# A change to a kernel

A Trainium2 kernel in Tile for eight cores. Each change is traced through the code before it is run; then its result is given, and at the end why.

## The inputs

From the reference program:

~~~python
kernel_name = 'mk_flamingo_gated_d1_seqx_r8_472787'
~~~

The reference program's inputs, by name, type and shape, before any split over the cores:

~~~text
x: bfloat16 [16, 128, 256]
fside_S2_0: bfloat16 [128]
ctx_2048: bfloat16 [16, 128, 256]
g_xattn: bfloat16 [1]
g_ffn: bfloat16 [1]
L0_xattn_k: bfloat16 [16, 256]
L0_ffn_Wr: bfloat16 [256, 8]
L0_ffn_We: bfloat16 [8, 256, 256]
L0_ffn_be: bfloat16 [8, 256]
~~~

## The kernel

This version passes the check below.

~~~python
import contextlib
from concourse import mybir
import concourse.bass as bass
from concourse.kernels.custom_comms.operand import DstId, remote_transfer
from concourse.libnrt import PhysicalAddress, get_dma_mask_from_physical, logical_to_physical_core_id
BF = mybir.dt.bfloat16
F32 = mybir.dt.float32
ALU = mybir.AluOpType
ACTF = mybir.ActivationFunctionType
ENG = mybir.EngineType
CORES = ("core_a", "core_b", "hbm")
P = 128
BIG = 3.0e38
def input_shard_spec():
    return {
        "x": (None, CORES, None),
        "ctx_2048": (None, CORES, None),
        "fside_S2_0": (CORES,),
        "L0_xattn_k": (CORES, None),
    }
def _phys(arm, rank):
    chip0 = arm.logical % 128 - arm.logical % 8
    return logical_to_physical_core_id(chip0 + rank, arm.node_id_4, trn_type="TRN2")
def _send_to_root(tc, cc, sem, land, res):
    for arm in tc.SwitchCoreId([ENG.Pool]):
        rank = arm.logical % 8
        root = _phys(arm, 0)
        mask = get_dma_mask_from_physical(arm.pa.phys, root)
        eng = [e for e in range(16) if mask >> e & 1]
        n = len(eng) // 8
        pnc = PhysicalAddress.from_phys(root).pnc
        cc.remote_dma_fused([
            remote_transfer(
                dst_ids=[DstId(rid=arm.pa.rid, pnc=pnc)],
                dma_engine_mask=sum(1 << e for e in eng[n * j:n * j + n]),
                remote_sem=sem.sem,
                src=res[16 * j:16 * j + 16, :],
                dst=land[16 * rank:16 * rank + 16, j, :],
            )
            for j in range(8)
        ])
        if rank == 0:
            total = 0
            for r in range(8):
                m = get_dma_mask_from_physical(_phys(arm, r), root)
                total += 8 * (m.bit_count() // 8)
            cc.wait_inc(sem, total, acquire=[land[:]])
def _store_root(tc, out, t, land):
    nc = tc.nc
    for arm in tc.SwitchCoreId([ENG.SP]):
        if arm.logical % 8 == 0:
            dst = out[:, :, :].rearrange("(t b) (r j) l -> t r b (j l)", t=2, j=8)[t]
            nc.sync.dma_start(out=dst, in_=land[:].rearrange("p j l -> p (j l)"))
def kernel(tc, ins, outs):
    nc = tc.nc
    x, ctx = ins["x"], ins["ctx_2048"]
    fs, kk = ins["fside_S2_0"], ins["L0_xattn_k"]
    gx, gf = ins["g_xattn"], ins["g_ffn"]
    Wr, We, be = ins["L0_ffn_Wr"], ins["L0_ffn_We"], ins["L0_ffn_be"]
    out = outs[0]
    R = range(2)
    PE, DVE, ACT, POOL = nc.tensor, nc.vector, nc.scalar, nc.gpsimd
    with contextlib.ExitStack() as es:
        sb = es.enter_context(tc.sbuf_pool(name="sb", bufs=1))
        ps = es.enter_context(tc.psum_pool(name="ps", bufs=1))
        def t_(name, shape, dt=BF):
            return sb.tile(shape, dt, name=name)
        def two(name, shape, dt=BF):
            return [t_(f"{name}{t}", shape, dt) for t in R]
        def misc(name, shape, dt=F32):
            return ps.tile(shape, dt, name=name, tag="misc", bufs=2)
        def bank(name, shape, dt=F32):
            return ps.tile(shape, dt, name=name, tag="y", bufs=4)
        es.enter_context(tc.manual_schedule(engines={ENG.PE, ENG.DVE, ENG.Activation, ENG.Pool, ENG.SP}))
        ident = t_("ident", [P, P])
        POOL.memset(ident[:], 0.0)
        POOL.affine_select(out=ident[:], in_=ident[:], compare_op=ALU.not_equal, fill=1.0, base=0, pattern=[[-1, P]], channel_multiplier=1)
        x_sb = t_("x_sb", [P, 2, 256])
        c_sb = t_("c_sb", [P, 2, 256])
        kpad = t_("kpad", [1, 2, 384])
        Tm = t_("Tm", [P, 640])
        g_sb = t_("g_sb", [P, 2])
        skip = t_("skip", [P, 1])
        wr_sb = t_("wr_sb", [P, 2, 8])
        be_sb = t_("be_sb", [8, 256])
        we_sb = [t_(f"we_sb{h}", [P, 2, 4, 256]) for h in R]
        DVE.memset(kpad[:, :, 0:128], 0.0)
        nc.sync.dma_start(out=x_sb[:], in_=x.rearrange("(t b) d l -> (b d) t l", t=2))
        ACT.dma_start(out=kpad[:, :, 128:384], in_=kk[:, :].unsqueeze(0))
        nc.sync.dma_start(out=c_sb[:], in_=ctx.rearrange("(t b) d l -> (b d) t l", t=2))
        ACT.preload_act_table(ACTF.Sigmoid)
        POOL.dma_start(out=g_sb[:, 0:1], in_=gx[:].unsqueeze(0).to_broadcast([P, 1]))
        POOL.dma_start(out=skip[:], in_=fs[:].unsqueeze(0).unsqueeze(2).to_broadcast([8, 16, 1]))
        POOL.dma_start(out=g_sb[:, 1:2], in_=gf[:].unsqueeze(0).to_broadcast([P, 1]))
        s = kpad[:, 0, 128:384]
        nc.sync.dma_start(out=Tm[:], in_=bass.AP(tensor=s.tensor, offset=s.offset, ap=[s.ap[0], [-1, P], [1, 640]]))
        nc.sync.dma_start(out=wr_sb[:], in_=Wr.rearrange("(c p) e -> p c e", p=P))
        for h in R:
            for c in R:
                nc.sync.dma_start(out=we_sb[h][:, c], in_=We[4 * h:4 * h + 4, 128 * c:128 * c + 128, :].rearrange("e p f -> p e f"))
        nc.sync.dma_start(out=be_sb[:], in_=be[:, :])
        land = two("land", [P, 8, 256])
        cc = es.enter_context(tc.collective(replica_groups=[list(range(8))], shared_outs=[l[:] for l in land], sems=2))
        warm = t_("warm", [P, 512])
        DVE.memset(warm[:], 0.0)
        eps = t_("eps", [P, 2], F32)
        mhalf = t_("mhalf", [P, 2], F32)
        DVE.memset(eps[:], 1e-5)
        DVE.memset(mhalf[:], -0.5)
        mx = two("mx", [P, 8], F32)
        for t in R:
            DVE.memset(mx[t][:], BIG)
        off = t_("off", [P, P])
        DVE.memset(off[:], -1.0 / 256)
        perm = t_("perm", [P, 8, 2, 8])
        DVE.tensor_copy(out=perm[:], in_=ident[:].rearrange("p (b h i) -> p i h b", h=2, i=8))
        permf = perm[:].rearrange("p i h b -> p (i h b)")
        cen = t_("cen", [P, P])
        DVE.tensor_scalar(out=cen[:], in0=ident[:], scalar1=-1.0 / 256, scalar2=None, op0=ALU.add)
        mr = t_("mr", [P, 16], F32)
        blk = t_("blk", [P, 16, 8])
        DVE.tensor_reduce(out=mr[:], in_=ident[:].rearrange("p (g i) -> p g i", i=8), axis=mybir.AxisListType.X, op=ALU.add)
        DVE.tensor_copy(out=blk[:], in_=mr[:].unsqueeze(2).to_broadcast([P, 16, 8]))
        junk = misc("junk", [P, 512])
        def filler(n, cols=512):
            for _ in range(n):
                PE.matmul(junk[:, 0:cols], lhsT=warm[:, 0:128], rhs=warm[:, 0:cols], start=True, stop=True)
        st = two("st", [P, 6], F32)
        mv1, ve1, rs1, rt1, sr1 = two("mv1", [P, 2], F32), *(two(n, [P, 1], F32) for n in ("ve1", "rs1", "rt1", "sr1"))
        xT, vT, cT, csT = (two(n, [P, 2, P]) for n in ("xT", "vT", "cT", "csT"))
        permr = two("permr", [P, P])
        xm, w, rc = (two(n, [P, 256]) for n in ("xm", "w", "rc"))
        kv = two("kv", [P, 2, 8, 8, 2, 8])
        prod = two("prod", [P, 2, 8, 8, 2, 8])
        tg = t_("tg", [P, 2], F32)
        tghn = t_("tghn", [P, 1], F32)
        bs = two("bs", [P, P])
        def stats1(t):
            DVE.bn_stats(out=st[t][:], in_=x_sb[:, t])
        def aggr1(t):
            DVE.bn_aggr(out=mv1[t][:], in_=st[t][:])
            DVE.tensor_scalar(out=ve1[t][:], in0=mv1[t][:, 1:2], scalar1=1e-5, scalar2=None, op0=ALU.add)
        def rstd1(t):
            POOL.tensor_tensor(out=rs1[t][:], in0=ve1[t][:], in1=mhalf[:, 0:1], op=ALU.pow)
            POOL.tensor_tensor(out=rt1[t][:], in0=rs1[t][:], in1=tg[:, 0:1], op=ALU.mult)
            POOL.tensor_tensor(out=permr[t][:], in0=permf, in1=rt1[t][:].to_broadcast([P, P]), op=ALU.mult)
        def perm_T(name, src, dst, copy, pool=bank, rhs=None):
            p = pool(name, [P, 2, P])
            for c in R:
                PE.matmul(p[:, c, :], lhsT=src[:, 128 * c:128 * c + 128], rhs=permf if rhs is None else rhs, start=True, stop=True)
            copy(out=dst[:], in_=p[:])
        def center(t, copy):
            p = bank(f"cenp{t}", [P, 2, P])
            for c in R:
                PE.matmul(p[:, c, :], lhsT=cen[:] if c == 0 else off[:], rhs=xT[t][:, 0, :], start=True, stop=False)
                PE.matmul(p[:, c, :], lhsT=off[:] if c == 0 else cen[:], rhs=xT[t][:, 1, :], start=False, stop=True)
            copy(out=vT[t][:], in_=p[:])
        def v4(a, c):
            return a[:, c].rearrange("p (i g) -> p i g", i=8)
        def v5(a, c):
            return a[:, c].rearrange("p (i h b) -> p i h b", i=8, h=2)
        def make_kv(eng, t, c):
            sh = [P, 8, 8, 16]
            eng.tensor_tensor(out=kv[t][:, c].rearrange("p i j h b -> p i j (h b)"), in0=v4(vT[t], c).unsqueeze(2).to_broadcast(sh),
                              in1=v4(cT[t], c).unsqueeze(1).to_broadcast(sh), op=ALU.mult)
        def conv(t, c, h):
            y = bank(f"y{t}{c}{h}", [P, 64, 8])
            def rhs(cc_):
                return kv[t][:, cc_, :, :, h, :].rearrange("p i j b -> p (i j) b")
            PE.matmul(y[:], lhsT=Tm[:, 384 * h:384 * h + 128], rhs=rhs(c), start=True, stop=(c == 0))
            if c == 1:
                PE.matmul(y[:], lhsT=Tm[:, 384 * h + 128:384 * h + 256], rhs=rhs(0), start=False, stop=True)
            return y
        def make_prod(t, c, h, y):
            DVE.tensor_tensor(out=prod[t][:, c, :, :, h, :], in0=y[:].rearrange("p (i j) b -> p i j b", i=8),
                              in1=v5(csT[t], c)[:, :, h, :].unsqueeze(2).to_broadcast([P, 8, 8, 8]), op=ALU.mult)
        def evac(t, c, h, y):
            ys = t_(f"ys{t}{c}{h}", [P, 64, 8])
            ACT.copy(out=ys[:], in_=y[:])
            return ys
        at = [ps.tile([P, 256], F32, name=f"at{t}") for t in R]
        def at_x(t):
            PE.matmul(at[t][:], lhsT=permf, rhs=x_sb[:, t], start=True, stop=False, skip_group_check=True)
        def at_skip(t):
            PE.matmul(at[t][:], lhsT=permf, rhs=rc[t][:], start=False, stop=False, skip_group_check=True)
        def at_sum(t, c):
            for i in range(8):
                PE.matmul(at[t][:, 128 * c:128 * c + 128], lhsT=prod[t][:, c, i].rearrange("p j h b -> p (j h b)"), rhs=ident[:],
                          start=False, stop=(c == 1 and i == 7), skip_group_check=True)
        def skip_v(t):
            POOL.tensor_tensor(out=xm[t][:], in0=x_sb[:, t], in1=mv1[t][:, 0:1].to_broadcast([P, 256]), op=ALU.subtract)
            POOL.tensor_tensor(out=w[t][:], in0=xm[t][:], in1=c_sb[:, t], op=ALU.mult)
            POOL.tensor_tensor(out=sr1[t][:], in0=skip[:], in1=rt1[t][:], op=ALU.mult)
            POOL.tensor_tensor(out=bs[t][:], in0=blk[:].rearrange("p g i -> p (g i)"), in1=sr1[t][:].to_broadcast([P, P]), op=ALU.mult)
        def skip_mm(t):
            sk = misc(f"sk{t}", [P, 256])
            PE.matmul(sk[:], lhsT=bs[t][:], rhs=w[t][:], start=True, stop=True)
            sks = t_(f"sks{t}", [P, 256])
            ACT.copy(out=sks[:], in_=sk[:])
            POOL.tensor_tensor(out=rc[t][:], in0=sks[:], in1=c_sb[:, t], op=ALU.mult)
        mv2, xc, xcT = two("mv2", [P, 2], F32), two("xc", [P, 256]), two("xcT", [P, 2, P])
        ve2, r0, r2 = (two(n, [P, 1], F32) for n in ("ve2", "r0", "r2"))
        wrn = t_("wrn", [P, 2, 8])
        fy, lgp = [[None] * 4 for _ in R], [None] * 2
        gate, gb = two("gate", [P, 8], F32), two("gb", [P, 8])
        def ffn_norm(t):
            DVE.bn_stats(out=st[t][:], in_=at[t][:])
            DVE.bn_aggr(out=mv2[t][:], in_=st[t][:])
            DVE.tensor_scalar(out=ve2[t][:], in0=mv2[t][:, 1:2], scalar1=1e-5, scalar2=0.25, op0=ALU.add, op1=ALU.mult)
            POOL.tensor_tensor(out=r0[t][:], in0=ve2[t][:], in1=mhalf[:, 0:1], op=ALU.pow)
            POOL.tensor_tensor(out=r2[t][:], in0=r0[t][:], in1=tghn[:], op=ALU.mult)
        def ffn_xc(t):
            ACT.activation(out=xc[t][:], in_=at[t][:], func=ACTF.Identity, bias=mv2[t][:, 0:1], scale=-1.0)
        def ffn_T(t):
            p = misc(f"xcTp{t}", [P, 2, P], BF)
            for c in R:
                PE.transpose(p[:, c, :], xc[t][:, 128 * c:128 * c + 128], ident[:])
            ACT.copy(out=xcT[t][:], in_=p[:])
        def ffn_lg(t):
            lgp[t] = misc(f"lg{t}", [P, 8])
            for c in R:
                PE.matmul(lgp[t][:], lhsT=xcT[t][:, c, :], rhs=wrn[:, c, :], start=(c == 0), stop=(c == 1))
        def ffn_mm(t, q):
            y = bank(f"f{t}{q}", [P, 2, 256])
            for c in R:
                PE.matmul(y[:].rearrange("p e f -> p (e f)"), lhsT=xcT[t][:, c, :],
                          rhs=we_sb[q // 2][:, c, 2 * (q % 2):2 * (q % 2) + 2].rearrange("p e f -> p (e f)"), start=(c == 0), stop=(c == 1))
            fy[t][q] = y
        def router(t):
            lg = lgp[t]
            m8, hs, d, sg, lr, mk, gm = (t_(f"{n}{t}", s, F32) for n, s in
                                         (("m8", [P, 8]), ("hs", [P, 1]), ("d", [P, 8]), ("sg", [P, 8]), ("lr", [P, 8]), ("mk", [P, 8]), ("gm", [P, 8])))
            DVE.max(out=m8[:], in_=lg[:])
            DVE.tensor_scalar(out=hs[:], in0=m8[:, 0:1], scalar1=m8[:, 1:2], scalar2=-0.5, op0=ALU.add, op1=ALU.mult)
            DVE.tensor_copy(out=mx[t][:, 0:2], in_=m8[:, 0:2])
            DVE.tensor_scalar(out=d[:], in0=lg[:], scalar1=hs[:], scalar2=None, op0=ALU.add)
            ACT.activation(out=sg[:], in_=d[:], func=ACTF.Sigmoid, scale=r0[t][:])
            DVE.match_replace(out=lr[:], in_to_replace=mx[t][:], in_values=lg[:], imm_value=3.2e38)
            DVE.tensor_scalar(out=mk[:], in0=lr[:], scalar1=3.1e38, scalar2=r2[t][:], op0=ALU.is_ge, op1=ALU.mult)
            DVE.tensor_tensor(out=gate[t][:], in0=mk[:], in1=sg[:], op=ALU.mult)
            POOL.tensor_scalar(out=gm[:], in0=lr[:], scalar1=3.1e38, scalar2=tg[:, 1:2], op0=ALU.is_ge, op1=ALU.mult)
            POOL.tensor_tensor(out=gb[t][:], in0=gm[:], in1=sg[:], op=ALU.mult)
        res, z, gT = two("res", [P, 256]), two("z", [P, 8, 256]), two("gT", [8, P])
        def z_act(t, e):
            ACT.activation(out=z[t][:, e], in_=fy[t][e // 2][:, e % 2], func=ACTF.Copy, scale=gate[t][:, e:e + 1])
        def z_dve(t, q):
            DVE.tensor_tensor(out=z[t][:, 2 * q:2 * q + 2], in0=fy[t][q][:], in1=gate[t][:, 2 * q:2 * q + 2].unsqueeze(2).to_broadcast([P, 2, 256]), op=ALU.mult)
        def bias_T(t):
            p = misc(f"gtp{t}", [8, P], BF)
            PE.transpose(p[:], gb[t][:], ident[:])
            DVE.tensor_copy(out=gT[t][:], in_=p[:])
            PE.matmul(at[t][:], lhsT=gT[t][:], rhs=be_sb[:], start=False, stop=False, skip_group_check=True)
        def comb(t, es_, last=None):
            for e in es_:
                PE.matmul(at[t][:], lhsT=ident[:], rhs=z[t][:, e], start=False, stop=(e == last), skip_group_check=True)
        filler(4)
        stats1(0)
        perm_T("xTp0", x_sb[:, 0], xT[0], ACT.copy)
        perm_T("xTp1", x_sb[:, 1], xT[1], DVE.tensor_copy)
        aggr1(0)
        ACT.activation(out=tg[:], in_=g_sb[:], func=ACTF.Tanh)
        rstd1(0)
        center(0, ACT.copy)
        stats1(1)
        aggr1(1)
        rstd1(1)
        perm_T("cTp0", c_sb[:, 0], cT[0], DVE.tensor_copy)
        center(1, ACT.copy)
        perm_T("cTp1", c_sb[:, 1], cT[1], ACT.copy)
        make_kv(DVE, 0, 0)
        perm_T("csTp0", c_sb[:, 0], csT[0], ACT.copy, misc, permr[0][:])
        make_kv(DVE, 0, 1)
        make_kv(POOL, 1, 1)
        DVE.tensor_scalar(out=tghn[:], in0=tg[:, 1:2], scalar1=-0.5, scalar2=None, op0=ALU.mult)
        make_kv(DVE, 1, 0)
        y = {}
        for h in R:
            y[0, 0, h] = conv(0, 0, h)
        perm_T("csTp1", c_sb[:, 1], csT[1], ACT.copy, misc, permr[1][:])
        for h in R:
            y[0, 1, h] = conv(0, 1, h)
        at_x(0)
        at_x(1)
        skip_v(0)
        skip_v(1)
        def prods(t, c):
            ys = evac(t, c, 1, y[t, c, 1])
            make_prod(t, c, 0, y[t, c, 0])
            make_prod(t, c, 1, ys)
        prods(0, 0)
        prods(0, 1)
        DVE.tensor_scalar(out=wrn[:], in0=wr_sb[:], scalar1=-1.0, scalar2=None, op0=ALU.mult)
        for h in R:
            y[1, 0, h] = conv(1, 0, h)
        at_sum(0, 0)
        for h in R:
            y[1, 1, h] = conv(1, 1, h)
        skip_mm(0)
        at_sum(0, 1)
        at_skip(0)
        prods(1, 0)
        ffn_norm(0)
        ffn_xc(0)
        prods(1, 1)
        ffn_T(0)
        skip_mm(1)
        at_sum(1, 0)
        ffn_lg(0)
        ffn_mm(0, 0)
        at_sum(1, 1)
        at_skip(1)
        ffn_mm(0, 1)
        router(0)
        ffn_norm(1)
        for q in (2, 3):
            ffn_mm(0, q)
        z_dve(0, 0)
        z_act(0, 2)
        ffn_xc(1)
        z_act(0, 3)
        ffn_T(1)
        z_act(0, 4)
        bias_T(0)
        ffn_lg(1)
        comb(0, (0, 1, 2, 3, 4))
        router(1)
        for e in range(5, 8):
            z_act(0, e)
        for q in range(2):
            ffn_mm(1, q)
        comb(0, (5, 6, 7), 7)
        ACT.copy(out=res[0][:], in_=at[0][:])
        for q in range(2, 4):
            ffn_mm(1, q)
        _send_to_root(tc, cc, cc.sems[0], land[0], res[0])
        _store_root(tc, out, 0, land[0])
        for q in R:
            z_dve(1, q)
        for e in range(4, 8):
            z_act(1, e)
        bias_T(1)
        comb(1, (0, 1, 4, 5, 2, 3, 6, 7), 7)
        ACT.copy(out=res[1][:], in_=at[1][:])
        _send_to_root(tc, cc, cc.sems[1], land[1], res[1])
        _store_root(tc, out, 1, land[1])
~~~

## The check

Each version is built for the chip and then run in the instruction-level simulator with its race detector on. The run must end, and the outputs must be finite and agree with the reference within bounds. A version can fail by a data race, a semaphore race, a deadlock, NaN or inf, wrong values, a read of memory that it has not written, or a refusal by the build. The simulator fills memory that was never written with NaN and refuses most reads of bytes that still belong to an earlier tile. Tile gives a tile its slot at its first write; tiles of one tag take their slots in the order in which the code first writes them, while other ready work may be reordered; a deadlock over slots is found when the kernel is built.

## Change 1, to the kernel above

~~~diff
--- before.py
+++ after.py
@@ -187,17 +187,20 @@
             for i in range(8):
                 PE.matmul(at[t][:, 128 * c:128 * c + 128], lhsT=prod[t][:, c, i].rearrange("p j h b -> p (j h b)"), rhs=ident[:],
                           start=False, stop=(c == 1 and i == 7), skip_group_check=True)
-        def skip_v(t):
+        def skip_xm(t):
             POOL.tensor_tensor(out=xm[t][:], in0=x_sb[:, t], in1=mv1[t][:, 0:1].to_broadcast([P, 256]), op=ALU.subtract)
+        def skip_w(t):
             POOL.tensor_tensor(out=w[t][:], in0=xm[t][:], in1=c_sb[:, t], op=ALU.mult)
+        def skip_bs(t):
             POOL.tensor_tensor(out=sr1[t][:], in0=skip[:], in1=rt1[t][:], op=ALU.mult)
             POOL.tensor_tensor(out=bs[t][:], in0=blk[:].rearrange("p g i -> p (g i)"), in1=sr1[t][:].to_broadcast([P, P]), op=ALU.mult)
+        sks = two("sks", [P, 256])
         def skip_mm(t):
             sk = misc(f"sk{t}", [P, 256])
             PE.matmul(sk[:], lhsT=bs[t][:], rhs=w[t][:], start=True, stop=True)
-            sks = t_(f"sks{t}", [P, 256])
-            ACT.copy(out=sks[:], in_=sk[:])
-            POOL.tensor_tensor(out=rc[t][:], in0=sks[:], in1=c_sb[:, t], op=ALU.mult)
+            ACT.copy(out=sks[t][:], in_=sk[:])
+        def skip_rc(t):
+            POOL.tensor_tensor(out=rc[t][:], in0=sks[t][:], in1=c_sb[:, t], op=ALU.mult)
         mv2, xc, xcT = two("mv2", [P, 2], F32), two("xc", [P, 256]), two("xcT", [P, 2, P])
         ve2, r0, r2 = (two(n, [P, 1], F32) for n in ("ve2", "r0", "r2"))
         wrn = t_("wrn", [P, 2, 8])
@@ -255,39 +258,45 @@
                 PE.matmul(at[t][:], lhsT=ident[:], rhs=z[t][:, e], start=False, stop=(e == last), skip_group_check=True)
         filler(4)
         stats1(0)
+        stats1(1)
         perm_T("xTp0", x_sb[:, 0], xT[0], ACT.copy)
+        aggr1(0)
+        aggr1(1)
         perm_T("xTp1", x_sb[:, 1], xT[1], DVE.tensor_copy)
-        aggr1(0)
-        ACT.activation(out=tg[:], in_=g_sb[:], func=ACTF.Tanh)
+        skip_xm(0)
         rstd1(0)
         center(0, ACT.copy)
-        stats1(1)
-        aggr1(1)
-        rstd1(1)
         perm_T("cTp0", c_sb[:, 0], cT[0], DVE.tensor_copy)
         center(1, ACT.copy)
+        ACT.activation(out=tg[:], in_=g_sb[:], func=ACTF.Tanh)
         perm_T("cTp1", c_sb[:, 1], cT[1], ACT.copy)
+        skip_w(0)
+        rstd1(1)
         make_kv(DVE, 0, 0)
+        make_kv(DVE, 0, 1)
+        skip_bs(0)
+        skip_xm(1)
         perm_T("csTp0", c_sb[:, 0], csT[0], ACT.copy, misc, permr[0][:])
-        make_kv(DVE, 0, 1)
-        make_kv(POOL, 1, 1)
         DVE.tensor_scalar(out=tghn[:], in0=tg[:, 1:2], scalar1=-0.5, scalar2=None, op0=ALU.mult)
         make_kv(DVE, 1, 0)
         y = {}
         for h in R:
             y[0, 0, h] = conv(0, 0, h)
-        perm_T("csTp1", c_sb[:, 1], csT[1], ACT.copy, misc, permr[1][:])
         for h in R:
             y[0, 1, h] = conv(0, 1, h)
         at_x(0)
         at_x(1)
-        skip_v(0)
-        skip_v(1)
+        perm_T("csTp1", c_sb[:, 1], csT[1], ACT.copy, misc, permr[1][:])
+        skip_mm(0)
+        skip_rc(0)
+        skip_w(1)
+        skip_bs(1)
         def prods(t, c):
             ys = evac(t, c, 1, y[t, c, 1])
             make_prod(t, c, 0, y[t, c, 0])
             make_prod(t, c, 1, ys)
         prods(0, 0)
+        make_kv(DVE, 1, 1)
         prods(0, 1)
         DVE.tensor_scalar(out=wrn[:], in0=wr_sb[:], scalar1=-1.0, scalar2=None, op0=ALU.mult)
         for h in R:
@@ -295,16 +304,16 @@
         at_sum(0, 0)
         for h in R:
             y[1, 1, h] = conv(1, 1, h)
-        skip_mm(0)
+        at_skip(0)
         at_sum(0, 1)
-        at_skip(0)
+        skip_mm(1)
+        skip_rc(1)
         prods(1, 0)
         ffn_norm(0)
         ffn_xc(0)
         prods(1, 1)
+        at_sum(1, 0)
         ffn_T(0)
-        skip_mm(1)
-        at_sum(1, 0)
         ffn_lg(0)
         ffn_mm(0, 0)
         at_sum(1, 1)
~~~

### Trace

1. The diff, hunk by hunk.
- Helpers: `skip_v` splits into `skip_xm` (xm, x_sb, mv1), `skip_w` (w, xm, c_sb) and `skip_bs` (sr1, skip, rt1, bs, blk). `sks` becomes a pair made outside the function; `skip_mm` loses the POOL product, which becomes `skip_rc` (rc, sks, c_sb).
- Front of the main sequence: `stats1(1)` and `aggr1(1)` move up; `skip_xm(0)` goes before `rstd1(0)`; the Tanh into `tg` moves below `center(1, ACT.copy)`; `rstd1(1)` moves below `cTp1`; `skip_w(0)`, `skip_bs(0)`, `skip_xm(1)` are placed; `make_kv(POOL, 1, 1)` goes away.
- Middle: `csTp1` moves after the four convs and `at_x`; `skip_mm(0)`, `skip_rc(0)`, `skip_w(1)`, `skip_bs(1)` come there; `make_kv(DVE, 1, 1)` goes between the two `prods`.
- Back: `at_skip(0)` before `at_sum(0, 1)`; `skip_mm(1)` and `skip_rc(1)` before `prods(1, 0)`; `at_sum(1, 0)` before `ffn_T(0)`.

2. The helper split. `sks[t]` is written by `ACT.copy(out=sks[t][:], in_=sk[:])` and read in `skip_rc(t)`. The calls come as `skip_mm(0)`, `skip_rc(0)` and later `skip_mm(1)`, `skip_rc(1)`, so each write precedes its read. The POOL product reads sks and c_sb, both SBUF; it does not touch PSUM, which the Trainium skill (PSUM) forbids to GpSimd. Two names of [128, 256] bf16 replace two of the same size. Closed.

3. Early statistics. `stats1(0)` writes st[0], `stats1(1)` writes st[1]; these are separate tiles. `aggr1(0)` and `aggr1(1)` then fill mv1[t] and ve1[t]. `skip_xm(0)` reads x_sb and mv1[0], both written above it. `skip_xm(1)` reads mv1[1], written by `aggr1(1)`. Nothing is read early here.

4. The moved Tanh. Who writes `tg` before its first read? The only writer is `ACT.activation(out=tg[:], in_=g_sb[:], func=ACTF.Tanh)`. The readers are `rt1` in `rstd1`, `tghn`, and `gm` in `router`.
The sequence after the change is: `aggr1(0)`, `aggr1(1)`, `xTp1`, `skip_xm(0)`, `rstd1(0)`, `center(0, ACT.copy)`, `cTp0`, `center(1, ACT.copy)`, and only then the Tanh.
`rstd1(0)` is unchanged and contains `POOL.tensor_tensor(out=rt1[t][:], in0=rs1[t][:], in1=tg[:, 0:1], op=ALU.mult)`.
So the code records a read of tg[:, 0:1] with no earlier write of that tile. Before the change the Tanh line stood directly above `rstd1(0)`.

5. Can something else fill tg or delay the read? `tg = t_("tg", [P, 2], F32)` is a fresh tile under its own name; no memset touches it. Dependencies are tracked from the order of the code, so a read that precedes the write gives no read-after-write edge; at most the later write waits for the earlier read. The POOL stream is manually scheduled, so `rt1[0]` stays where it is written. The read therefore meets a tile that no instruction has yet written, which moreover has no slot until its first write. The suspicion does not close.

6. What the bad value would reach: `rt1[0]` feeds `permr[0]`, then csTp0 and csT[0], then prod[0], and also `sr1[0]`, bs[0], sk0 and rc[0]. The `rstd1(1)` call comes after the Tanh, so t = 1 has a written tg. `tghn` also comes after it.

7. The `misc` tag, two slots. With two slots: junk 0, csTp0 1, csTp1 0, sk0 1, sk1 0, xcTp0 1, lg0 0. csTp1 needs junk's last access, the opening `filler(4)`. sk0 needs the ACT copy of csTp0, issued earlier on ACT. sk1 needs the copy of csTp1, xcTp0 the copy of sk0, lg0 the copy of sk1; all stand earlier. No cycle arises.

8. The `y` tag, four slots. Trip four: y011 reuses the slot of cTp0's successor set, specifically that of cTp1 by count, 10th after 6th, whose copy is on ACT before. y100, y101, y110 and y111 take the slots that y000, y001, y010 and y011 free; y000 and y001 are read in `prods(0, 0)` earlier, y010 and y011 in `prods(0, 1)` earlier. `make_kv(DVE, 1, 1)` precedes `conv(1, 1, h)`, and DVE reaches it after `prods(0, 0)`, which of the `y` tiles needs only y000 and y001. Closed.

9. The `at` accumulation. `at_x(0)` starts bank at0; `at_skip(0)` now follows `at_sum(0, 0)` and carries `start=False, stop=False`. rc[0] is written by `skip_rc(0)` long before. `at_sum(0, 1)` now ends the set ahead of `ffn_norm(0)`. The later stop flag has no hardware effect by the Trainium skill (PSUM). For t = 1, `skip_rc(1)` precedes `at_skip(1)`. Closed.

10. Weighing. The moves of the skip chain, the kv product and the PSUM slots hold. The one fault is certain on every schedule: `rstd1(0)` reads `tg` ahead of the only line that writes it. The forecast is that this shows first as a read of memory never written, at the `rt1[0]` product, before any NaN could travel to an output.

Verdict before the run: it reads memory that it has not written, or goes out of bounds (chance of passing: 3 in 100).

### Result

The version read memory that it had not written, or went out of bounds.

~~~text
concourse.bass_interp.WorkerFailure: Worker process crashed during simulation: 1 (exit code 1), 2 (exit code 1), 3 (exit code 1), 4 (exit code 1), 5 (exit code 1), 6 (exit code 1), 7 (exit code 1), 8 (exit code 1)
Worker 1 raised RuntimeError: Attempt to read data for sbuf tensor tg_190 (id: 61) accessed memory that's uninitialized
(The other workers' errors are in this exception's `raised`, and on stderr.)
~~~

## Trying a fix

Steps 4 and 5 found this fault: the message's `tg_190` is the `tg` tile, read at `rt1[0]` in `rstd1(0)` before its only writer. Id 61 and worker 1 add nothing. The repair puts Tanh ahead of `rstd1(0)` again; every other move stays.

~~~diff
--- before.py
+++ after.py
@@ -265,9 +265,9 @@
         perm_T("xTp1", x_sb[:, 1], xT[1], DVE.tensor_copy)
         skip_xm(0)
+        ACT.activation(out=tg[:], in_=g_sb[:], func=ACTF.Tanh)
         rstd1(0)
         center(0, ACT.copy)
         perm_T("cTp0", c_sb[:, 0], cT[0], DVE.tensor_copy)
         center(1, ACT.copy)
-        ACT.activation(out=tg[:], in_=g_sb[:], func=ACTF.Tanh)
         perm_T("cTp1", c_sb[:, 1], cT[1], ACT.copy)
         skip_w(0)
~~~

Every read of `tg` now follows its write. On ACT the Tanh waits only for the `g_sb` DMAs, issued earlier, so no cycle forms. The slots are unchanged: two of `misc`, four of `y` and two `at` tiles, eight banks. `make_kv(DVE, 1, 1)` precedes `conv(1, 1, h)`, and each `skip_rc` follows its `skip_mm`. The remaining risk is a second fault in the reordered streams that the first one hid; none shows in the recount. Chance of passing: 94 in 100.

The patched version passed the check.

The pass confirms that the moved Tanh was the fault and that no second one lay behind it under this check; the patched version was not run on a chip. The patch cures the fault. It gives up the Tanh's later place on ACT, below the two `center` copies, which again stand behind it. Calling `rstd1(0)` below the Tanh's later place would also supply the order.

## Why change 1 failed

The rule that decides the case is the check's: memory must be written before it is read. Before the change, the Tanh line directly above `rstd1(0)` protected the product.

A chip would be harmed too (not run): the engines synchronise only through semaphores, by the Trainium skill's architecture overview, so with no wait the product would take whatever bytes lay there, and `permr[0]` and `bs[0]` would carry them on.

The trace in hindsight. The forecast was right, and steps 4 and 5 decided it.

Step 8 has a false recount. It says "y011 reuses the slot of cTp0's successor set, specifically that of cTp1 by count, 10th after 6th". In its own list y010 is ninth and takes cenp1's slot, fifth; y011 is tenth and takes cTp1's, sixth. So cTp1 is right, but "cTp0's successor set" is not: cTp0, fourth, is followed in its slot by y001, eighth.

The pass of the patched version settles the doubts on the `misc` and `y` slots, `at_skip(0)` and the skip chain for the simulator.

To carry over. When a producing line is moved down in a Tile kernel, or a reader is moved up, list every reader of its tile, those inside helper functions included, and check that the first call of each still stands below the write.
